# Windowed convolutional attention block with normalization, projection and residual convolutions

A Trainium2 kernel in raw Bass, and a series of changes to it. Each change is traced through the code, then its result is given.

For each of four images the kernel normalizes the input per channel, builds query, key and value by a split half-precision convolution, applies layer normalization, and runs biased softmax attention on window pairs. A projection adds into `xr`, and two convolutions with a GELU between them, followed by residual adds, give the output. The sync queue moves data, while the tensor, scalar, vector and gpsimd engines each run the same software-pipelined `step` sequence over 32 pairs, with stages offset by the index `i`. Two-, four- and eight-deep buffers in SBUF and fixed PSUM tensors carry values between engines. Every cross-engine order comes from semaphores; in the image loop their running counts are compared with expressions in the image, row, pair and tile numbers.

## The inputs

The reference program's inputs, by name, type and shape:

~~~text
x: float32 [4, 32, 128, 128]
L0_conv_qw: float32 [32, 32, 3, 3]
L0_conv_qb: float32 [32]
L0_conv_kw: float32 [32, 32, 3, 3]
L0_conv_kb: float32 [32]
L0_conv_vw: float32 [32, 32, 3, 3]
L0_conv_vb: float32 [32]
L0_conv_gq: float32 [128]
L0_conv_bq: float32 [128]
L0_conv_gk: float32 [128]
L0_conv_bk: float32 [128]
L0_conv_gv: float32 [128]
L0_conv_bv: float32 [128]
L0_conv_bias_table: float32 [225, 8]
L0_conv_proj_w: float32 [128, 128]
L0_conv_proj_b: float32 [128]
L0_conv_c1w: float32 [32, 32, 3, 3]
L0_conv_c1b: float32 [32]
L0_conv_c2w: float32 [32, 32, 3, 3]
L0_conv_c2b: float32 [32]
~~~

## The kernel

This version passes the check below.

~~~python
from contextlib import ExitStack
import numpy as np
import concourse.bass as bass
from concourse import mybir
F32 = mybir.dt.float32
F16 = mybir.dt.float16
BF16 = mybir.dt.bfloat16
ALU = mybir.AluOpType
ACT = mybir.ActivationFunctionType
AX = mybir.AxisListType
RMAX = bass.bass_isa.ReduceOp.max
P = 128
B, C, IMG = 4, 32, 128
WIN = 16
TS = WIN // 2
TOK = TS * TS
E = 4 * C
HEADS = 8
HD = E // HEADS
HP = HEADS // 2
NROW = IMG // WIN
NWIN = IMG // WIN
PAIRS = NROW * NWIN // 2
G = IMG // 2
NT = G * G
HALO = TS + 1
QKV = 3 * E
VW = 2 * HD + 1
GN_EPS = 1e-5
LN_EPS = 1e-5
SCALE = (C // HEADS) ** -0.5
XN_UP = 64.0
W_TOP = 16.0
QK_TOP = 8192.0
LN_BOUND = float(E) ** 0.5
GQ, BQ, GK, BK, EVEN, ODD, GV, BV, PB, C1B, C2B = range(11)
NVEC = 11
T1R = 5
T1N = (G + 1) // T1R
T2R = 8
T2N = G // T2R
def conv_attention(nc, x_al, x_sh, mask, wqkv, bqkv, bias_t, proj_t, vecs, w1, w2, ident, sel_mean, sel_ones, tok_ident, out):
    with ExitStack() as ctx:
        def sb(name, shape, dt=F32):
            return ctx.enter_context(nc.sbuf_tensor(name, shape, dt))
        def psum(name, shape, dt=F32):
            return ctx.enter_context(nc.psum_tensor(name, shape, dt))
        def sem(name):
            return ctx.enter_context(nc.semaphore(name))
        y_ps = [psum(f"y_ps{i}", [P, 512]) for i in range(2)]
        t_ps = psum("t_ps", [P, 2, 2, P])
        s_ps = psum("s_ps", [P, 2, 512])
        pt_ps = psum("pt_ps", [P, HP, P])
        o_ps = psum("o_ps", [P, HP, 2, VW])
        ox_ps = psum("ox_ps", [P, 512])
        vec = sb("vec", [P, NVEC])
        idf = sb("idf", [P, P])
        selm = sb("selm", [P, P])
        tokid = sb("tokid", [P, TOK])
        maskt = sb("maskt", [P, HALO * HALO])
        ones_f = sb("ones_f", [P, P])
        ones_b = sb("ones_b", [P, P], BF16)
        wst = sb("wst", [P, 4, QKV])
        w_hi = sb("w_hi", [P, 4, QKV], F16)
        w_lo = sb("w_lo", [P, 4, QKV], F16)
        bst = sb("bst", [P, QKV])
        b_parts = sb("b_parts", [P, QKV], BF16)
        b_tmp = sb("b_tmp", [P, QKV], BF16)
        biasS = sb("biasS", [P, 2, HP * TOK])
        projw = sb("projw", [P, P])
        projg = sb("projg", [P, P])
        w1s = sb("w1s", [P, 4, P])
        w2s = sb("w2s", [P, 4, P])
        amax = sb("amax", [P, 8])
        amax_all = sb("amax_all", [P, 8])
        cw = sb("cw", [P, 3])
        sw = sb("sw", [P, 3])
        eps_y = sb("eps_y", [P, 3])
        cqk = sb("cqk", [P, 4])
        qk_aff = sb("qk_aff", [P, 4])
        s_inv = sb("s_inv", [P, 1])
        neg_half = sb("neg_half", [P, 4])
        pbias = sb("pbias", [P, 1])
        wait_slot = sb("wait_slot", [P, 1])
        xst = sb("xst", [P, NT])
        gst = sb("gst", [P, 8, 6])
        gmv = sb("gmv", [P, 2])
        gm = sb("gm", [P, 8])
        maskr = sb("maskr", [P, HALO * HALO])
        xr = sb("xr", [P, G + 2, G + 2])
        hgrid = sb("hgrid", [P, G + 1, G + 1])
        xf = [sb(f"xf{i}", [P, 512]) for i in range(2)]
        yt = [sb(f"yt{i}", [P, 512]) for i in range(2)]
        xs = [sb(f"xs{i}", [P, NWIN, HALO * HALO]) for i in range(2)]
        xnf = [sb(f"xnf{i}", [P, NWIN, HALO * HALO]) for i in range(2)]
        x_hi = [sb(f"x_hi{i}", [P, 4, NWIN * TOK], F16) for i in range(2)]
        x_lo = [sb(f"x_lo{i}", [P, 4, NWIN * TOK], F16) for i in range(2)]
        ot = [sb(f"ot{i}", [P, 512]) for i in range(2)]
        ln_st = [sb(f"ln_st{i}", [P, 3, 6]) for i in range(2)]
        ln_mv = [sb(f"ln_mv{i}", [P, 3, 2]) for i in range(2)]
        ln_ve = [sb(f"ln_ve{i}", [P, 3]) for i in range(2)]
        ln_rs = [sb(f"ln_rs{i}", [P, 3]) for i in range(2)]
        ln_nm = [sb(f"ln_nm{i}", [P, 3]) for i in range(2)]
        ln_nr = [sb(f"ln_nr{i}", [P, 3]) for i in range(2)]
        qk_n = [sb(f"qk_n{i}", [P, 2, P]) for i in range(2)]
        v_bd = [sb(f"v_bd{i}", [P, HP, 2, VW]) for i in range(8)]
        sc = [sb(f"sc{i}", [P, HP, 2, TOK]) for i in range(4)]
        mx = [sb(f"mx{i}", [P, HP, 2]) for i in range(2)]
        pt = [sb(f"pt{i}", [P, HP, P]) for i in range(2)]
        rs = [sb(f"rs{i}", [P, HP, 2]) for i in range(2)]
        on = [sb(f"on{i}", [P, 2, 2, HP, HD]) for i in range(2)]
        qk_t = [sb(f"qk_t{i}", [P, 2, 2 * P]) for i in range(2)]
        q_hi = [sb(f"q_hi{i}", [P, 4, 2, TOK], F16) for i in range(2)]
        q_lo = [sb(f"q_lo{i}", [P, 4, 2, TOK], F16) for i in range(2)]
        k_hi = [sb(f"k_hi{i}", [P, 2 * P], F16) for i in range(2)]
        k_lo = [sb(f"k_lo{i}", [P, 2 * P], F16) for i in range(2)]
        loaded_consts = sem("loaded_consts")
        setup_dve = sem("setup_dve")
        setup_pool = sem("setup_pool")
        setup_act = sem("setup_act")
        setup_pe = sem("setup_pe")
        weights_ready = sem("weights_ready")
        loaded_xst = sem("loaded_xst")
        loaded_xs = [sem(f"loaded_xs{i}") for i in range(2)]
        gn_chain = sem("gn_chain")
        gn_pe = sem("gn_pe")
        gn_dve = sem("gn_dve")
        gn_pool = sem("gn_pool")
        image_scaled = sem("image_scaled")
        xr_begun = sem("xr_begun")
        xn_done = sem("xn_done")
        xhi_done = sem("xhi_done")
        xlo_done = sem("xlo_done")
        conv_done = sem("conv_done")
        ln_stats = sem("ln_stats")
        ln_moments = sem("ln_moments")
        ln_var_eps = sem("ln_var_eps")
        ln_scales = sem("ln_scales")
        ln_qk = sem("ln_qk")
        ln_v = sem("ln_v")
        tr_done = sem("tr_done")
        qkt_done = sem("qkt_done")
        qk_hi_done = sem("qk_hi_done")
        qk_split = sem("qk_split")
        scores_done = sem("scores_done")
        biased = sem("biased")
        maxed = sem("maxed")
        shifted = sem("shifted")
        exped = sem("exped")
        ptr_done = sem("ptr_done")
        pt_copied = sem("pt_copied")
        pv_done = sem("pv_done")
        sums_inv = sem("sums_inv")
        normed = sem("normed")
        ot_done = sem("ot_done")
        ot_copied = sem("ot_copied")
        proj_done = sem("proj_done")
        xr_added = sem("xr_added")
        c1_done = sem("c1_done")
        gelu_done = sem("gelu_done")
        h_border = sem("h_border")
        c2_done = sem("c2_done")
        xf_loaded = [sem(f"xf_loaded{i}") for i in range(2)]
        res_added = sem("res_added")
        ln_pow = sem("ln_pow")
        h_rows = sem("h_rows")
        scores_bank = sem("scores_bank")
        y_ready = sem("y_ready")
        stored = [sem(f"stored{i}") for i in range(2)]
        NCONST = 13
        BODY, BODIES = 8, 2
        PROLOGUE = range(-6, BODY)
        EPILOGUE = range(BODY * (1 + BODIES), PAIRS + 4)
        head_pair = [hp for bank in range(2) for hp in range(bank, HP, 2)]
        c_ps = [y_ps[0][:, :], y_ps[1][:, :], s_ps[:, 0, :], s_ps[:, 1, :]]
        def steps(e, b, step):
            for i in PROLOGUE:
                step(i, b * PAIRS, b * (PAIRS // 2), b * NROW, b * (NROW // 2), 0)
            with e.Fori(0, BODIES) as t:
                for i in range(BODY, 2 * BODY):
                    step(i, b * PAIRS + t * BODY, b * (PAIRS // 2) + t * (BODY // 2), b * NROW + t * (BODY // 4),
                         b * (NROW // 2) + t * (BODY // 8), t * (BODY // 4))
            for i in EPILOGUE:
                step(i, b * PAIRS, b * (PAIRS // 2), b * NROW, b * (NROW // 2), 0)
        def at_offset(t, a):
            return t[:, a, :].rearrange("p (w i j) -> p w i j", w=NWIN, i=TS)
        def shifted_groups(t, a):
            g = t[:, :, :].rearrange("p w (i j) -> p w i j", i=HALO)
            return g[:, :, a // 2:a // 2 + TS, a % 2:a % 2 + TS]
        def has(n):
            return 0 <= n < PAIRS
        block = ctx.enter_context(nc.Block())
        @block.sync
        def _(sp):
            for dst, src in ((vec, vecs), (idf, ident), (selm, sel_mean), (ones_f, sel_ones), (tokid, tok_ident),
                             (maskt, mask), (wst, wqkv), (bst, bqkv), (biasS, bias_t), (projw, proj_t),
                             (w1s, w1), (w2s, w2)):
                full = tuple(slice(None) for _ in dst.shape)
                sp.dma_start(dst[full], src).then_inc(loaded_consts, 16)
            with sp.Fori(0, B) as b:
                sp.wait_ge(xr_begun, b)
                sp.dma_start(xst[:, :], x_al[b]).then_inc(loaded_xst, 16)
                for r in range(NROW):
                    if r >= 2:
                        sp.wait_ge(xn_done, b * NROW + (r - 1))
                    else:
                        sp.wait_ge(xn_done, b * NROW)
                    sp.dma_start(xs[r % 2][:, :, :], x_sh[b, :, r, :].rearrange("p (w t) -> p w t", w=NWIN)).then_inc(
                        loaded_xs[r % 2], 16)
                for t in range(T2N):
                    if t >= 2:
                        sp.wait_ge(res_added, b * T2N + (t - 1))
                    else:
                        sp.wait_ge(res_added, b * T2N)
                    sp.dma_start(xf[t % 2][:, :], x_al[b, :, 512 * t:512 * (t + 1)]).then_inc(xf_loaded[t % 2], 16)
                    if t >= 1:
                        sp.wait_ge(y_ready, b * T2N + t)
                        sp.dma_start(out[b, :, 512 * (t - 1):512 * t], yt[(t - 1) % 2][:, :]).then_inc(
                            stored[(t - 1) % 2], 16)
                sp.wait_ge(y_ready, b * T2N + T2N)
                sp.dma_start(out[b, :, 512 * (T2N - 1):], yt[(T2N - 1) % 2][:, :]).then_inc(stored[(T2N - 1) % 2], 16)
            for i in range(2):
                sp.wait_ge(stored[i], 16 * B * T2N // 2)
        @block.vector
        def _(v):
            n = [0]
            def link(ins):
                n[0] += 1
                ins.then_inc(setup_dve, 1)
                v.wait_ge(setup_dve, n[0])
            v.memset(neg_half[:, :], -0.5)
            v.memset(xr[:, :, :], 0.0)
            v.memset(b_parts[:, :], 0.0)
            for t in v_bd:
                v.memset(t[:, :, :, :], 0.0)
            for t in on:
                v.memset(t[:, :, :, :, :], 0.0)
            link(v.memset(hgrid[:, :, :], 0.0))
            for t in v_bd:
                v.memset(t[0:64, :, 0, VW - 1:VW], 1.0)
                v.memset(t[64:128, :, 1, VW - 1:VW], 1.0)
            v.wait_ge(loaded_consts, 16 * 12)
            for t in range(3):
                v.tensor_reduce(amax[:, t:t + 1], wst[:, :, E * t:E * (t + 1)], AX.XY, ALU.max,
                                apply_absolute_value=True)
            for j in range(4):
                ins = v.tensor_reduce(amax[:, 3 + j:4 + j], vec[:, j:j + 1], AX.X, ALU.max, apply_absolute_value=True)
            link(ins)
            v.tensor_copy(ones_b[:, :], ones_f[:, :]).then_inc(weights_ready, 1)
            v.wait_ge(setup_pool, 1)
            link(v.tensor_scalar(sw[:, :], amax_all[:, 0:3], 1e-15, None, ALU.max))
            link(v.reciprocal(cw[:, :], sw[:, :]))
            link(v.tensor_scalar(sw[:, :], cw[:, :], W_TOP, None, ALU.mult))
            link(v.tensor_scalar(cw[:, :], sw[:, :], XN_UP, None, ALU.mult))
            link(v.tensor_tensor(eps_y[:, :], cw[:, :], cw[:, :], ALU.mult))
            link(v.tensor_scalar(eps_y[:, :], eps_y[:, :], LN_EPS, None, ALU.mult))
            for j in range(2):
                g0 = 3 + 2 * j
                link(v.tensor_scalar(cqk[:, j:j + 1], amax_all[:, g0:g0 + 1], LN_BOUND, 1e-15, ALU.mult, ALU.max))
                link(v.tensor_tensor(cqk[:, 2 + j:3 + j], cqk[:, j:j + 1], amax_all[:, g0 + 1:g0 + 2], ALU.add))
            link(v.reciprocal(cqk[:, 0:2], cqk[:, 2:4]))
            link(v.tensor_scalar(cqk[:, 0:2], cqk[:, 0:2], QK_TOP, None, ALU.mult))
            for j in range(2):
                link(v.tensor_scalar(qk_aff[:, 2 * j:2 * j + 2], vec[:, 2 * j:2 * j + 2], cqk[:, j:j + 1], None,
                                     ALU.mult))
            link(v.tensor_tensor(s_inv[:, :], cqk[:, 2:3], cqk[:, 3:4], ALU.mult))
            link(v.tensor_scalar(s_inv[:, :], s_inv[:, :], SCALE / (QK_TOP * QK_TOP), None, ALU.mult))
            for t in range(3):
                cols = slice(E * t, E * (t + 1))
                link(v.tensor_scalar(wst[:, :, cols], wst[:, :, cols], sw[:, t:t + 1], None, ALU.mult))
                link(v.tensor_scalar(bst[:, cols], bst[:, cols], cw[:, t:t + 1], None, ALU.mult))
            link(v.tensor_copy(w_hi[:, :, :], wst[:, :, :]))
            link(v.tensor_tensor(w_lo[:, :, :], wst[:, :, :], w_hi[:, :, :], ALU.subtract))
            for j in range(3):
                link(v.tensor_copy(b_tmp[:, :], bst[:, :]))
                link(v.tensor_copy(b_parts[32 * j:32 * j + 32, :], b_tmp[32 * j:32 * j + 32, :]))
                link(v.tensor_tensor(bst[:, :], bst[:, :], b_tmp[:, :], ALU.subtract))
            link(v.tensor_scalar(projg[:, :], projw[:, :], vec[:, GV:GV + 1], None, ALU.mult))
            v.wait_ge(setup_pe, 1)
            link(v.tensor_tensor(pbias[:, :], ox_ps[:, 0:1], vec[:, PB:PB + 1], ALU.add))
            v.tensor_copy(amax[:, 0:1], amax_all[:, 0:1]).then_inc(weights_ready, 1)
            with v.Fori(0, B) as b:
                v.wait_ge(loaded_xst, 16 * b + 16)
                for j in range(8):
                    ins = v.bn_stats(gst[:, j, :], xst[:, 512 * j:512 * (j + 1)])
                ins.then_inc(gn_chain, 1)
                v.wait_ge(gn_chain, b * 7 + 1)
                v.tensor_copy(wait_slot[:, :], vec[:, 0:1])
                v.bn_aggr(gmv[:, :], gst[:, :, :]).then_inc(gn_dve, 1)
                v.wait_ge(gn_pe, b * 2 + 1)
                v.tensor_copy(gm[:, 0:1], ox_ps[:, 0:1]).then_inc(gn_chain, 1)
                v.wait_ge(gn_chain, b * 7 + 2)
                v.tensor_tensor(gm[:, 1:2], gmv[:, 0:1], gm[:, 0:1], ALU.subtract).then_inc(gn_chain, 1)
                v.wait_ge(gn_chain, b * 7 + 3)
                v.scalar_tensor_tensor(gm[:, 2:3], gm[:, 1:2], gm[:, 1:2], gmv[:, 1:2], ALU.mult, ALU.add).then_inc(
                    gn_dve, 1)
                v.wait_ge(gn_pe, b * 2 + 2)
                v.tensor_scalar(gm[:, 3:4], ox_ps[:, 0:1], GN_EPS, None, ALU.add).then_inc(gn_dve, 1)
                v.wait_ge(gn_pool, b + 1)
                v.tensor_scalar(maskr[:, :], maskt[:, :], gm[:, 4:5], XN_UP, ALU.mult, ALU.mult).then_inc(gn_chain, 1)
                v.tensor_tensor(gm[:, 5:6], gm[:, 0:1], gm[:, 4:5], ALU.mult).then_inc(gn_chain, 1)
                v.wait_ge(gn_chain, b * 7 + 5)
                v.tensor_tensor(gm[:, 6:7], pbias[:, :], gm[:, 5:6], ALU.subtract).then_inc(gn_chain, 1)
                v.wait_ge(gn_chain, b * 7 + 6)
                v.tensor_scalar(xr[:, 1:G + 1, 1:G + 1], xst[:, :].rearrange("p (i j) -> p i j", i=G),
                                gm[:, 4:5], gm[:, 6:7], ALU.mult, ALU.add).then_inc(xr_begun, 1)
                v.tensor_copy(gm[:, 7:8], gm[:, 6:7]).then_inc(gn_chain, 1)
                def step(i, p0, h0, r0, rr0, row0):
                    if i % 4 == 2 and (i + 6) // 4 < NROW:
                        r = (i + 6) // 4
                        v.wait_ge(loaded_xs[r % 2], (rr0 + (r // 2 + 1)) * 16)
                        if r >= 2:
                            v.wait_ge(xlo_done, r0 + (r - 1))
                        v.scalar_tensor_tensor(
                            xnf[r % 2][:, :, :], xs[r % 2][:, :, :], gm[:, 0:1],
                            maskr[:, :].unsqueeze(1).to_broadcast([P, NWIN, HALO * HALO]),
                            ALU.subtract, ALU.mult).then_inc(xn_done, 1)
                    if has(i + 4):
                        m = i + 4
                        v.wait_ge(conv_done, p0 + (m + 1))
                        if m >= 2:
                            v.wait_ge(ln_scales, p0 + (m - 1))
                        for t in range(3):
                            ins = v.bn_stats(ln_st[m % 2][:, t, :], y_ps[m % 2][:, E * t:E * (t + 1)])
                        ins.then_inc(ln_stats, 1)
                        v.wait_ge(ln_stats, p0 + (m + 1))
                        v.tensor_copy(wait_slot[:, :], vec[:, 0:1])
                        for t in range(3):
                            ins = v.bn_aggr(ln_mv[m % 2][:, t, :], ln_st[m % 2][:, t, :])
                        ins.then_inc(ln_moments, 1)
                    if i % 2 == 1 and has(i + 1):
                        h = (i + 1) // 2
                        v.wait_ge(qkt_done, h0 + (h + 1))
                        if h >= 2:
                            v.wait_ge(scores_done, p0 + (2 * h - 2))
                        for par in range(2):
                            v.tensor_scalar(q_hi[h % 2][:, :, par, :],
                                            qk_t[h % 2][:, 0, :].rearrange("p (w t) -> p w t", w=4), vec[:, EVEN + par:EVEN + par + 1], None, ALU.mult)
                        v.tensor_copy(k_hi[h % 2][:, :], qk_t[h % 2][:, 1, :]).then_inc(qk_hi_done, 1)
                        v.wait_ge(qk_hi_done, h0 + (h + 1))
                        for par in range(2):
                            v.scalar_tensor_tensor(q_lo[h % 2][:, :, par, :],
                                                   qk_t[h % 2][:, 0, :].rearrange("p (w t) -> p w t", w=4),
                                                   vec[:, EVEN + par:EVEN + par + 1], q_hi[h % 2][:, :, par, :],
                                                   ALU.mult, ALU.subtract)
                        v.tensor_tensor(k_lo[h % 2][:, :], qk_t[h % 2][:, 1, :], k_hi[h % 2][:, :],
                                        ALU.subtract).then_inc(qk_split, 1)
                    if i % 4 == 3 and i >= 7:
                        r = (i - 7) // 4
                        v.wait_ge(proj_done, r0 + (r + 1))
                        rows = xr[:, bass.ds((row0 + r) * TS + 1, TS), 1:G + 1].rearrange("p i (w j) -> p w i j", w=NWIN)
                        v.tensor_tensor(rows, rows, ox_ps[:, :].rearrange("p (w i j) -> p w i j", w=NWIN, i=TS),
                                        ALU.add).then_inc(xr_added, 1)
                    if has(i):
                        v.wait_ge(scores_done, p0 + (i + 1))
                        if i >= 4:
                            v.wait_ge(ptr_done, p0 + (i - 3))
                        v.scalar_tensor_tensor(sc[i % 4][:, :, :, :].rearrange("p (a h) w k -> p a (h w k)", a=2),
                                               s_ps[:, :, 0:256], s_inv[:, 0:1], biasS[:, :, :],
                                               ALU.mult, ALU.add).then_inc(biased, 1)
                        v.wait_ge(biased, p0 + (i + 1))
                        if i >= 2:
                            v.wait_ge(shifted, p0 + (i - 1))
                        v.tensor_reduce(mx[i % 2][:, :, :], sc[i % 4][:, :, :, :], AX.X, ALU.max).then_inc(maxed, 1)
                    if has(i - 2):
                        m = i - 2
                        v.wait_ge(pv_done, p0 + (m + 1))
                        v.reciprocal(rs[m % 2][:, :, :], o_ps[:, :, :, VW - 1]).then_inc(sums_inv, 1)
                        v.wait_ge(sums_inv, p0 + (m + 1))
                        if m >= 2:
                            v.wait_ge(ot_done, p0 + (m - 1))
                        for par in range(2):
                            q = slice(64 * par, 64 * par + 64)
                            ins = v.tensor_tensor(
                                on[m % 2][q, :, par, :, :],
                                o_ps[q, :, :, HD * par:HD * (par + 1)].rearrange("p h w d -> p w h d"),
                                rs[m % 2][q, :, :].rearrange("p h w -> p w h").unsqueeze(3).to_broadcast(
                                    [64, 2, HP, HD]),
                                ALU.mult)
                        ins.then_inc(normed, 1)
                steps(v, b, step)
                v.wait_ge(gelu_done, b * T1N + T1N)
                v.memset(hgrid[64:128, 0:1, :], 0.0)
                v.memset(hgrid[0:64, G:G + 1, :], 0.0).then_inc(h_rows, 1)
                v.wait_ge(h_rows, b + 1)
                for q in range(4):
                    out_of = 0 if q % 2 else G
                    ins = v.memset(hgrid[32 * q:32 * q + 32, :, out_of:out_of + 1], 0.0)
                ins.then_inc(h_border, 1)
                for t in range(T2N):
                    v.wait_ge(c2_done, b * T2N + (t + 1))
                    v.wait_ge(stored[t % 2], (b * (T2N // 2) + t // 2) * 16)
                    v.scalar_tensor_tensor(yt[t % 2][:, :].rearrange("p (i j) -> p i j", i=T2R),
                                           c_ps[t % 4].rearrange("p (i j) -> p i j", i=T2R), vec[:, C2B:C2B + 1],
                                           xr[:, 1 + T2R * t:1 + T2R * (t + 1), 1:G + 1],
                                           ALU.add, ALU.add).then_inc(res_added, 1)
                    v.wait_ge(res_added, b * T2N + (t + 1))
                    v.wait_ge(xf_loaded[t % 2], (b * (T2N // 2) + (t // 2 + 1)) * 16)
                    v.tensor_tensor(yt[t % 2][:, :], yt[t % 2][:, :], xf[t % 2][:, :], ALU.add).then_inc(y_ready, 1)
        @block.gpsimd
        def _(pool):
            pool.wait_ge(setup_dve, 2)
            pool.partition_all_reduce(amax_all[:, 0:7], amax[:, 0:7], P, RMAX).then_inc(setup_pool, 1)
            pool.wait_ge(weights_ready, 2)
            with pool.Fori(0, B) as b:
                pool.wait_ge(gn_dve, b * 3 + 3)
                pool.tensor_tensor(gm[:, 4:5], gm[:, 3:4], neg_half[:, 0:1], ALU.pow).then_inc(gn_pool, 1)
                def step(i, p0, h0, r0, rr0, row0):
                    if i % 4 == 2 and (i + 6) // 4 < NROW:
                        r = (i + 6) // 4
                        pool.wait_ge(xhi_done, r0 + (r + 1))
                        if r >= 2:
                            pool.wait_ge(conv_done, p0 + (4 * r - 4))
                        for a in range(4):
                            ins = pool.tensor_tensor(at_offset(x_lo[r % 2], a), shifted_groups(xnf[r % 2], a),
                                                     at_offset(x_hi[r % 2], a), ALU.subtract)
                        ins.then_inc(xlo_done, 1)
                    if has(i + 4):
                        m = i + 4
                        j = m % 2
                        pool.wait_ge(ln_moments, p0 + (m + 1))
                        if m >= 2:
                            pool.wait_ge(ln_v, p0 + (m - 1))
                        pool.tensor_tensor(ln_ve[j][:, :], ln_mv[j][:, :, 1], eps_y[:, :], ALU.add)
                        pool.tensor_scalar(ln_nm[j][:, :], ln_mv[j][:, :, 0], -1.0, None, ALU.mult).then_inc(
                            ln_var_eps, 1)
                        pool.wait_ge(ln_var_eps, p0 + (m + 1))
                        pool.tensor_tensor(ln_rs[j][:, :], ln_ve[j][:, :], neg_half[:, 0:3], ALU.pow).then_inc(
                            ln_pow, 1)
                        pool.wait_ge(ln_pow, p0 + (m + 1))
                        pool.tensor_tensor(ln_nr[j][:, :], ln_nm[j][:, :], ln_rs[j][:, :], ALU.mult).then_inc(
                            ln_scales, 1)
                    if has(i):
                        pool.wait_ge(maxed, p0 + (i + 1))
                        pool.tensor_tensor(sc[i % 4][:, :, :, :], sc[i % 4][:, :, :, :],
                                           mx[i % 2][:, :, :].unsqueeze(3).to_broadcast([P, HP, 2, TOK]),
                                           ALU.subtract).then_inc(shifted, 1)
                steps(pool, b, step)
        @block.scalar
        def _(act):
            act.wait_ge(weights_ready, 2)
            with act.Fori(0, B) as b:
                def step(i, p0, h0, r0, rr0, row0):
                    if i % 4 == 2 and (i + 6) // 4 < NROW:
                        r = (i + 6) // 4
                        act.wait_ge(xn_done, r0 + (r + 1))
                        if r >= 2:
                            act.wait_ge(conv_done, p0 + (4 * r - 4))
                        for a in range(4):
                            ins = act.activation(at_offset(x_hi[r % 2], a), shifted_groups(xnf[r % 2], a), ACT.Copy)
                        ins.then_inc(xhi_done, 1)
                    if i % 2 == 1 and has(i + 1):
                        h = (i + 1) // 2
                        act.wait_ge(tr_done, p0 + (2 * h + 2))
                        if h >= 2:
                            act.wait_ge(qk_split, h0 + (h - 1))
                        for t in range(2):
                            ins = act.activation(qk_t[h % 2][:, t, :], t_ps[:, t, :, :].rearrange("p a n -> p (a n)"),
                                                 ACT.Identity, scale=qk_aff[:, 2 * t:2 * t + 1],
                                                 bias=qk_aff[:, 2 * t + 1:2 * t + 2])
                        ins.then_inc(qkt_done, 1)
                    if has(i + 4):
                        m = i + 4
                        j = m % 2
                        act.wait_ge(ln_scales, p0 + (m + 1))
                        if m >= 2:
                            act.wait_ge(tr_done, p0 + (m - 1))
                        for t in range(2):
                            ins = act.activation(qk_n[j][:, t, :], y_ps[j][:, E * t:E * (t + 1)], ACT.Identity,
                                                 scale=ln_rs[j][:, t:t + 1], bias=ln_nr[j][:, t:t + 1])
                        ins.then_inc(ln_qk, 1)
                        if m >= 8:
                            act.wait_ge(pv_done, p0 + (m - 7))
                        for w in range(2):
                            q = slice(64 * w, 64 * w + 64)
                            ins = act.activation(
                                v_bd[m % 8][q, :, w, 0:2 * HD],
                                y_ps[j][q, 2 * E:3 * E].rearrange("p (h d) -> p h d", h=HP), ACT.Identity,
                                scale=ln_rs[j][q, 2:3], bias=ln_nr[j][q, 2:3])
                        ins.then_inc(ln_v, 1)
                    if has(i):
                        act.wait_ge(shifted, p0 + (i + 1))
                        act.activation(sc[i % 4][:, :, :, :], sc[i % 4][:, :, :, :], ACT.Exp).then_inc(exped, 1)
                    if has(i - 1):
                        m = i - 1
                        act.wait_ge(ptr_done, p0 + (m + 1))
                        if m >= 2:
                            act.wait_ge(pv_done, p0 + (m - 1))
                        act.activation(pt[m % 2][:, :, :], pt_ps[:, :, :], ACT.Copy).then_inc(pt_copied, 1)
                    if i % 4 == 2 and i >= 6:
                        r = (i - 6) // 4
                        act.wait_ge(ot_done, p0 + (4 * r + 4))
                        if r >= 2:
                            act.wait_ge(proj_done, r0 + (r - 1))
                        act.activation(ot[r % 2][:, :], ox_ps[:, :], ACT.Copy).then_inc(ot_copied, 1)
                steps(act, b, step)
                for t in range(T1N):
                    act.wait_ge(c1_done, b * T1N + (t + 1))
                    act.activation(hgrid[:, T1R * t:T1R * (t + 1), :],
                                   c_ps[t % 4][:, 0:T1R * (G + 1)].rearrange("p (i j) -> p i j", i=T1R), ACT.Gelu,
                                   bias=vec[:, C1B:C1B + 1]).then_inc(gelu_done, 1)
        @block.tensor
        def _(pe):
            pe.wait_ge(loaded_consts, 16 * 12)
            pe.matmul(ox_ps[:, 0:1], projw[:, :], vec[:, BV:BV + 1], start=True, stop=True).then_inc(setup_pe, 1)
            pe.wait_ge(weights_ready, 2)
            with pe.Fori(0, B) as b:
                pe.wait_ge(gn_dve, b * 3 + 1)
                pe.matmul(ox_ps[:, 0:1], selm[:, :], gmv[:, 0:1], start=True, stop=True).then_inc(gn_pe, 1)
                pe.wait_ge(gn_dve, b * 3 + 2)
                pe.matmul(ox_ps[:, 0:1], selm[:, :], gm[:, 2:3], start=True, stop=True).then_inc(gn_pe, 1)
                def step(i, p0, h0, r0, rr0, row0):
                    if has(i + 4):
                        m = i + 4
                        r, s = m // 4, m % 4
                        if s == 0:
                            pe.wait_ge(xhi_done, r0 + (r + 1))
                            pe.wait_ge(xlo_done, r0 + (r + 1))
                        if m >= 2:
                            pe.wait_ge(ln_v, p0 + (m - 1))
                        else:
                            pe.wait_ge(res_added, b * T2N)
                        y = y_ps[m % 2][:, 0:QKV]
                        pe.matmul(y, ones_b[0:96, :], b_parts[0:96, :], start=True, stop=False)
                        for a in range(4):
                            for xx, ww in ((x_hi, w_hi), (x_hi, w_lo), (x_lo, w_hi)):
                                ins = pe.matmul(y, xx[r % 2][:, a, P * s:P * (s + 1)], ww[:, a, :],
                                                start=False, stop=(a == 3 and xx is x_lo))
                        ins.then_inc(conv_done, 1)
                    if i % 4 == 3 and i >= 7:
                        r = (i - 7) // 4
                        pe.wait_ge(ot_copied, r0 + (r + 1))
                        pe.matmul(ox_ps[:, :], projg[:, :], ot[r % 2][:, :], start=True, stop=True).then_inc(
                            proj_done, 1)
                    if has(i + 3):
                        m = i + 3
                        pe.wait_ge(ln_qk, p0 + (m + 1))
                        if m % 2 == 0 and m >= 2:
                            pe.wait_ge(qkt_done, h0 + m // 2)
                        for t in range(2):
                            ins = pe.transpose(t_ps[:, t, m % 2, :], qk_n[m % 2][:, t, :], idf[:, :])
                        ins.then_inc(tr_done, 1)
                    if has(i):
                        h = i // 2
                        pe.wait_ge(qk_split, h0 + (h + 1))
                        if i >= 1:
                            pe.wait_ge(biased, p0 + i)
                        for hp in range(HP):
                            rows = slice(32 * hp, 32 * hp + 32)
                            if hp >= 2:
                                pe.wait_ge(scores_bank, (p0 + i) * 2 + (hp - 1))
                            for w in range(2):
                                tok = slice(P * (i % 2) + TOK * w, P * (i % 2) + TOK * (w + 1))
                                c0 = (hp // 2) * 128 + TOK * w
                                for n, (qq, kk) in enumerate(((q_hi, k_hi), (q_hi, k_lo), (q_lo, k_hi))):
                                    ins = pe.matmul(s_ps[:, hp % 2, c0:c0 + TOK], qq[h % 2][rows, 2 * (i % 2) + w, :, :].rearrange("p a t -> p (a t)"),
                                                    kk[h % 2][rows, tok], start=(n == 0), stop=(n == 2))
                            if hp < 2:
                                ins.then_inc(scores_bank, 1)
                        ins.then_inc(scores_done, 1)
                    if has(i - 1):
                        m = i - 1
                        pe.wait_ge(exped, p0 + (m + 1))
                        if m >= 1:
                            pe.wait_ge(pt_copied, p0 + m)
                        for g in range(HP):
                            ins = pe.transpose(pt_ps[:, g, :], sc[m % 4][:, g, :, :].rearrange("p w k -> p (w k)"),
                                               idf[:, :])
                        ins.then_inc(ptr_done, 1)
                    if has(i - 2):
                        m = i - 2
                        pe.wait_ge(pt_copied, p0 + (m + 1))
                        if m >= 1:
                            pe.wait_ge(normed, p0 + m)
                        for g in range(HP):
                            ins = pe.matmul(o_ps[:, g, :, :].rearrange("p w d -> p (w d)"), pt[m % 2][:, g, :],
                                            v_bd[m % 8][:, g, :, :].rearrange("p w d -> p (w d)"),
                                            start=True, stop=True)
                        ins.then_inc(pv_done, 1)
                    if has(i - 3):
                        m = i - 3
                        pe.wait_ge(normed, p0 + (m + 1))
                        if m % 4 == 0 and m >= 4:
                            pe.wait_ge(xr_added, r0 + m // 4)
                        for w in range(2):
                            c0 = P * (m % 4) + TOK * w
                            ins = pe.matmul(ox_ps[:, c0:c0 + TOK], on[m % 2][:, w, :, :, :].rearrange(
                                "p a h d -> p (a h d)"), tokid[:, :], start=True, stop=True)
                        ins.then_inc(ot_done, 1)
                steps(pe, b, step)
                pe.wait_ge(xr_added, b * NROW + NROW)
                pe.wait_ge(ln_v, b * PAIRS + PAIRS)
                pe.wait_ge(biased, b * PAIRS + PAIRS)
                for t in range(T1N):
                    if t >= 4:
                        pe.wait_ge(gelu_done, b * T1N + (t - 3))
                    for a in range(4):
                        ay, ax = a // 2, a % 2
                        ins = pe.matmul(c_ps[t % 4][:, 0:T1R * (G + 1)], w1s[:, a, :],
                                        xr[:, T1R * t + ay:T1R * (t + 1) + ay, ax:ax + G + 1],
                                        start=(a == 0), stop=(a == 3))
                    ins.then_inc(c1_done, 1)
                pe.wait_ge(h_border, b + 1)
                for t in range(T2N):
                    if t >= 4:
                        pe.wait_ge(res_added, b * T2N + (t - 3))
                    for a in range(4):
                        ay, ax = a // 2, a % 2
                        ins = pe.matmul(c_ps[t % 4], w2s[:, a, :],
                                        hgrid[:, T2R * t + ay:T2R * (t + 1) + ay, ax:ax + G],
                                        start=(a == 0), stop=(a == 3))
                    ins.then_inc(c2_done, 1)
def _phases(n):
    p = np.arange(P)
    return p // (2 * C), p // C % 2, p % C
def _group_weights(w, e_out, shift):
    py, px, ci = _phases(P)
    oy, ox, co = e_out
    wp = np.zeros((P, 4, len(co)), w.dtype)
    for a in range(4):
        ky = (2 * (a // 2) + shift[0] * py[:, None] + shift[1] * oy[None, :] + shift[2]) + 0 * co[None, :]
        kx = (2 * (a % 2) + shift[0] * px[:, None] + shift[1] * ox[None, :] + shift[2]) + 0 * co[None, :]
        ok = (ky >= 0) & (ky < 3) & (kx >= 0) & (kx < 3)
        k, m = np.nonzero(ok)
        wp[k, a, m] = w[co[m], ci[k], ky[k, m], kx[k, m]]
    return wp
def kernel(**inputs):
    import concourse.bacc as _bacc
    from concourse.bass_utils import run_bass_kernel_spmd as _run
    arrays, outputs = _lay_out(inputs)
    nc = _bacc.Bacc("TRN2", target_bir_lowering=False, num_devices=1)
    args = {n: nc.dram_tensor(f"in_{n}_dram", a.shape, mybir.dt.from_np(a.dtype), kind="ExternalInput").ap()
            for n, a in arrays.items()}
    out = nc.dram_tensor("out_0_dram", (B, P, NT), F32, kind="ExternalOutput").ap()
    conv_attention(nc, out=out, **args)
    r = _run(nc, [{f"in_{n}_dram": a for n, a in arrays.items()}], core_ids=[0])
    y = r.results[0]["out_0_dram"].reshape(B, 2, 2, C, G, G)
    return np.ascontiguousarray(y.transpose(0, 3, 4, 1, 5, 2)).reshape(B, C, IMG, IMG)
def _lay_out(inputs):
    g = {k.replace("L0_conv_", ""): np.asarray(v) for k, v in inputs.items()}
    x = g["x"]
    xp = x.reshape(B, C, G, 2, G, 2).transpose(0, 3, 5, 1, 2, 4)
    x_al = np.ascontiguousarray(xp).reshape(B, P, NT)
    win = xp.reshape(B, 2, 2, C, NROW, TS, NWIN, TS)
    x_sh = np.zeros((B, 2, 2, C, NROW, NWIN, HALO, HALO), x.dtype)
    mask = np.zeros((2, 2, C, HALO, HALO), np.float32)
    for py in range(2):
        for px in range(2):
            x_sh[:, py, px, :, :, :, py:py + TS, px:px + TS] = win[:, py, px].transpose(0, 1, 2, 4, 3, 5)
            mask[py, px, :, py:py + TS, px:px + TS] = 1.0
    x_sh = x_sh.reshape(B, P, NROW, NWIN * HALO * HALO)
    mask = mask.reshape(P, HALO * HALO)
    e = np.arange(E)
    e_nat = (e // 2 % 2, e % 2, e // 4)
    order = [hp for bank in range(2) for hp in range(bank, HP, 2)]
    e_v = np.concatenate([e[2 * HD * hp:2 * HD * (hp + 1)] for hp in order])
    r_v = np.concatenate([e[HD * (2 * hp + par):HD * (2 * hp + par + 1)] for par in range(2) for hp in order])
    e_ph = _phases(P)
    e_m = e_ph[2] * 4 + e_ph[0] * 2 + e_ph[1]
    nat_v = tuple(a[e_v] for a in e_nat)
    wqkv = np.concatenate([_group_weights(g["qw"], e_nat, (-1, -1, 1)), _group_weights(g["kw"], e_nat, (-1, -1, 1)),
                           _group_weights(g["vw"], nat_v, (-1, -1, 1))], axis=2)
    bqkv = np.concatenate([g["qb"][e_nat[2]], g["kb"][e_nat[2]], g["vb"][nat_v[2]]])
    bqkv = np.ascontiguousarray(np.broadcast_to(bqkv, (P, QKV)))
    w1 = _group_weights(g["c1w"], e_ph, (1, 1, -1))
    w2 = _group_weights(g["c2w"], e_ph, (-1, -1, 1))
    pos = np.stack(np.meshgrid(np.arange(TS), np.arange(TS), indexing="ij")).reshape(2, -1)
    rel = pos[:, :, None] - pos[:, None, :] + TS - 1
    full = g["bias_table"][rel[0] * (2 * TS - 1) + rel[1]]
    bias_t = np.stack([full[:, :, [2 * hp + par for hp in order]] for par in range(2)])
    bias_t = np.broadcast_to(bias_t.transpose(0, 1, 3, 2)[:, :, :, None, :], (2, TOK, HP, 2, TOK))
    bias_t = np.ascontiguousarray(bias_t).reshape(P, 2, HP * TOK)
    proj_t = np.ascontiguousarray(g["proj_w"][e_m][:, r_v].T)
    even = (e // HD % 2 == 0).astype(np.float32)
    vecs = np.stack([g["gq"], g["bq"], g["gk"], g["bk"], even, 1 - even, g["gv"][r_v], g["bv"][r_v],
                     g["proj_b"][e_m], g["c1b"][e_ph[2]], g["c2b"][e_ph[2]]], axis=1)
    ident = np.eye(P, dtype=np.float32)
    sel_mean = (e[:, None] % C == e[None, :] % C).astype(np.float32) / 4
    sel_ones = np.zeros((P, P), np.float32)
    sel_ones[[0, 32, 64]] = 1.0
    tok_ident = np.tile(np.eye(TOK, dtype=np.float32), (2, 1))
    arrays = dict(x_al=x_al, x_sh=x_sh, mask=mask, wqkv=wqkv, bqkv=bqkv, bias_t=bias_t, proj_t=proj_t, vecs=vecs,
                  w1=w1, w2=w2, ident=ident, sel_mean=sel_mean, sel_ones=sel_ones, tok_ident=tok_ident)
    return {k: np.ascontiguousarray(v) for k, v in arrays.items()}, None
~~~

## The check

Each version is built for the chip and then run in the instruction-level simulator with its race detector on. The run must end, and the outputs must be finite and agree with the reference within bounds. A version can fail by a data race (a PSUM bank conflict among them), a semaphore race, a deadlock, NaN or inf, wrong values, a read of memory that it has not written, or a refusal by the build. The simulator fills memory that was never written with NaN and refuses most reads of bytes that still belong to an earlier tile.

## Change 1, to the kernel above

~~~diff
--- before.py
+++ after.py
@@ -443,7 +443,7 @@
                 def step(i, p0, h0, r0, rr0, row0):
                     if i % 4 == 2 and (i + 6) // 4 < NROW:
                         r = (i + 6) // 4
-                        act.wait_ge(xn_done, r0 + (r + 1))
+                        act.wait_ge(xn_done, r0 + (r + 1) + 1)
                         if r >= 2:
                             act.wait_ge(conv_done, p0 + (4 * r - 4))
                         for a in range(4):
~~~

The scalar engine's wait on `xn_done` before its copies of `xnf` into `x_hi` is raised by one, to `r0 + (r + 1) + 1`. Two things are to be checked: whether the vector engine can write row `r + 1` of `xnf` without first waiting on a `conv_done` that needs row `r` of `x_hi`, and whether `xn_done` reaches the count asked for at the last row of the last image.

`PROLOGUE` starts at `i = -6`, where the vector engine writes row 0 of `xnf` and `xn_done` becomes 1. It writes row 1 at `i = -2`. Between the two, at `i = -4`, `has(i + 4)` holds with `m = 0`, and the engine stops at `v.wait_ge(conv_done, p0 + (m + 1))`, which asks for 1. The tensor engine gives that increment only after `pe.wait_ge(xhi_done, r0 + (r + 1))`, also for 1. `xhi_done` rises after the scalar engine's copies of row 0, and those now wait for `xn_done` at 2. The second increment stands behind the vector engine's `conv_done` wait, so the circle vector, tensor, scalar, vector is closed. The gpsimd engine is held on `xhi_done` too.

At the far end, `xn_done` is incremented once per row, `B * NROW` = 32 times in all. For row 7 of image 3 the wait asks for 24 + 8 + 1 = 33. This is a second wait that cannot be met, but the circle closes at row 0 of image 0, so it is met first and the kernel deadlocks.

Verdict: it deadlocks.

Result: the version deadlocked.

~~~text
DeadlockException: Deadlock detected!
simulate(): machine quiescent with 20 timeline(s) still parked — deadlock:
  core 0 I-1314: parked on SemWait { wait: SyncWait { sync_type: semaphore, id: 116, ant_name: Some("xhi_done"), wait_mode: sem_ge_reg, wait_value: None, wait_reg: Some("Pool_tmp_1311") }, receive_overhead_ns: 35 }
  core 0 I-1315: parked on DeviceAcquire { device: Engine { engine: Pool, component: WAIT_STAGE }, role: OTHER, parts: DeviceParts { mask: 65535, mode: 0 } }
  core 0 I-1316: parked on DeviceAcquire { device: Engine { engine: Pool, component: WAIT_STAGE }, role: OTHER, parts: DeviceParts { mask: 65535, mode: 0 } }
  core 0 I-1317: parked on DeviceAcquire { device: Engine { engine: Pool, component: WAIT_STAGE }, role: OTHER, parts: DeviceParts { mask: 65535, mode: 0 } }
[cut]
~~~

## Change 2, to the kernel above

~~~diff
--- before.py
+++ after.py
@@ -389,7 +389,7 @@
                 ins.then_inc(h_border, 1)
                 for t in range(T2N):
                     v.wait_ge(c2_done, b * T2N + (t + 1))
-                    v.wait_ge(stored[t % 2], (b * (T2N // 2) + t // 2) * 16)
+                    v.wait_ge(stored[t % 2], (b * (T2N // 2) + t // 2 + 1) * 16)
                     v.scalar_tensor_tensor(yt[t % 2][:, :].rearrange("p (i j) -> p i j", i=T2R),
                                            c_ps[t % 4].rearrange("p (i j) -> p i j", i=T2R), vec[:, C2B:C2B + 1],
                                            xr[:, 1 + T2R * t:1 + T2R * (t + 1), 1:G + 1],
~~~

The vector engine's wait on `stored[t % 2]` before the first add into `yt[t % 2]` now asks for one more completed store. Two things are to be checked: whether `stored[t % 2]` can reach 16 at `b = 0`, `t = 0` before any `y_ready` increment, and whether at later tiles every store counted by the wait can be issued by the sync queue before that tile's add.

`stored[0]` is incremented only by the sync queue's stores of even tiles. The store of tile 0 is issued in the queue's trip `t = 1`, behind `sp.wait_ge(y_ready, b * T2N + t)`, which asks for 1 when `b = 0`. `y_ready` is incremented only by the second add of a tile, and for tile 0 that add stands after the changed wait, which asks for (0 + 0 + 1) * 16 = 16. The vector engine therefore waits for the store of tile 0, the sync queue waits for `y_ready` at 1, and `y_ready` waits for the vector engine. The circle is closed with `stored[0]` at 0. The tensor engine runs four tiles ahead and stops at `t = 4`, where it wants `res_added` at 1.

At a later tile the wait counts `b * 4 + t // 2 + 1` stores on `stored[t % 2]`. The last of those is the store of tile `t` itself, which needs `y_ready` at `b * 8 + t + 1` and so that tile's second add. Every tile has the same circle, and the kernel deadlocks at the first.

Verdict: it deadlocks.

Result: the version deadlocked.

~~~text
DeadlockException: Deadlock detected!
simulate(): machine quiescent with 46 timeline(s) still parked — deadlock:
  core 0 I-1229: parked on SemWait { wait: SyncWait { sync_type: semaphore, id: 154, ant_name: Some("stored0"), wait_mode: sem_ge_reg, wait_value: None, wait_reg: Some("DVE_tmp_382") }, receive_overhead_ns: 7 }
  core 0 I-1231: parked on DeviceAcquire { device: Engine { engine: DVE, component: WAIT_STAGE }, role: OTHER, parts: DeviceParts { mask: 65535, mode: 0 } }
  core 0 I-1306: parked on SemWait { wait: SyncWait { sync_type: semaphore, id: 111, ant_name: Some("gn_dve"), wait_mode: sem_ge_reg, wait_value: None, wait_reg: Some("Pool_tmp_1303") }, receive_overhead_ns: 35 }
[cut]
~~~

## Change 3, to the kernel above

~~~diff
--- before.py
+++ after.py
@@ -198,29 +198,29 @@
                 full = tuple(slice(None) for _ in dst.shape)
                 sp.dma_start(dst[full], src).then_inc(loaded_consts, 16)
             with sp.Fori(0, B) as b:
-                sp.wait_ge(xr_begun, b)
+                sp.wait_ge(xr_begun, b + 1)
                 sp.dma_start(xst[:, :], x_al[b]).then_inc(loaded_xst, 16)
                 for r in range(NROW):
                     if r >= 2:
-                        sp.wait_ge(xn_done, b * NROW + (r - 1))
+                        sp.wait_ge(xn_done, b * NROW + r)
                     else:
-                        sp.wait_ge(xn_done, b * NROW)
+                        sp.wait_ge(xn_done, b * NROW + 1)
                     sp.dma_start(xs[r % 2][:, :, :], x_sh[b, :, r, :].rearrange("p (w t) -> p w t", w=NWIN)).then_inc(
                         loaded_xs[r % 2], 16)
                 for t in range(T2N):
                     if t >= 2:
-                        sp.wait_ge(res_added, b * T2N + (t - 1))
+                        sp.wait_ge(y_ready, b * T2N + (t - 1) + 1)
                     else:
-                        sp.wait_ge(res_added, b * T2N)
+                        sp.wait_ge(y_ready, b * T2N + 1)
                     sp.dma_start(xf[t % 2][:, :], x_al[b, :, 512 * t:512 * (t + 1)]).then_inc(xf_loaded[t % 2], 16)
                     if t >= 1:
-                        sp.wait_ge(y_ready, b * T2N + t)
+                        sp.wait_ge(y_ready, b * T2N + t + 1)
                         sp.dma_start(out[b, :, 512 * (t - 1):512 * t], yt[(t - 1) % 2][:, :]).then_inc(
                             stored[(t - 1) % 2], 16)
-                sp.wait_ge(y_ready, b * T2N + T2N)
+                sp.wait_ge(y_ready, b * T2N + T2N + 1)
                 sp.dma_start(out[b, :, 512 * (T2N - 1):], yt[(T2N - 1) % 2][:, :]).then_inc(stored[(T2N - 1) % 2], 16)
             for i in range(2):
-                sp.wait_ge(stored[i], 16 * B * T2N // 2)
+                sp.wait_ge(stored[i], 16 * B * T2N // 2 + 16)
         @block.vector
         def _(v):
             n = [0]
@@ -228,9 +228,13 @@
                 n[0] += 1
                 ins.then_inc(setup_dve, 1)
                 v.wait_ge(setup_dve, n[0])
-            v.memset(neg_half[:, :], -0.5)
+            v.memset(neg_half[:, :], -0.5).then_inc(xr_begun, 1)
+            v.memset(wait_slot[:, :], 0.0).then_inc(xn_done, 1)
+            v.memset(s_inv[:, :], 0.0).then_inc(res_added, 1)
+            v.memset(pbias[:, :], 0.0).then_inc(y_ready, 1)
+            v.memset(maskr[:, :], 0.0).then_inc(stored[0], 16)
+            v.memset(gm[:, :], 0.0).then_inc(stored[1], 16)
             v.memset(xr[:, :, :], 0.0)
-            v.memset(b_parts[:, :], 0.0)
             for t in v_bd:
                 v.memset(t[:, :, :, :], 0.0)
             for t in on:
@@ -389,12 +393,12 @@
                 ins.then_inc(h_border, 1)
                 for t in range(T2N):
                     v.wait_ge(c2_done, b * T2N + (t + 1))
-                    v.wait_ge(stored[t % 2], (b * (T2N // 2) + t // 2) * 16)
+                    v.wait_ge(stored[t % 2], (b * (T2N // 2) + t // 2 + 1) * 16)
                     v.scalar_tensor_tensor(yt[t % 2][:, :].rearrange("p (i j) -> p i j", i=T2R),
                                            c_ps[t % 4].rearrange("p (i j) -> p i j", i=T2R), vec[:, C2B:C2B + 1],
                                            xr[:, 1 + T2R * t:1 + T2R * (t + 1), 1:G + 1],
                                            ALU.add, ALU.add).then_inc(res_added, 1)
-                    v.wait_ge(res_added, b * T2N + (t + 1))
+                    v.wait_ge(res_added, b * T2N + (t + 1) + 1)
                     v.wait_ge(xf_loaded[t % 2], (b * (T2N // 2) + (t // 2 + 1)) * 16)
                     v.tensor_tensor(yt[t % 2][:, :], yt[t % 2][:, :], xf[t % 2][:, :], ALU.add).then_inc(y_ready, 1)
         @block.gpsimd
@@ -443,7 +447,7 @@
                 def step(i, p0, h0, r0, rr0, row0):
                     if i % 4 == 2 and (i + 6) // 4 < NROW:
                         r = (i + 6) // 4
-                        act.wait_ge(xn_done, r0 + (r + 1))
+                        act.wait_ge(xn_done, r0 + (r + 1) + 1)
                         if r >= 2:
                             act.wait_ge(conv_done, p0 + (4 * r - 4))
                         for a in range(4):
@@ -519,7 +523,7 @@
                         if m >= 2:
                             pe.wait_ge(ln_v, p0 + (m - 1))
                         else:
-                            pe.wait_ge(res_added, b * T2N)
+                            pe.wait_ge(res_added, b * T2N + 1)
                         y = y_ps[m % 2][:, 0:QKV]
                         pe.matmul(y, ones_b[0:96, :], b_parts[0:96, :], start=True, stop=False)
                         for a in range(4):
@@ -603,7 +607,7 @@
                 pe.wait_ge(h_border, b + 1)
                 for t in range(T2N):
                     if t >= 4:
-                        pe.wait_ge(res_added, b * T2N + (t - 3))
+                        pe.wait_ge(res_added, b * T2N + (t - 3) + 1)
                     for a in range(4):
                         ay, ax = a // 2, a % 2
                         ins = pe.matmul(c_ps[t % 4], w2s[:, a, :],
~~~

Six setup memsets pre-increment `xr_begun`, `xn_done`, `res_added`, `y_ready` and both `stored`, waits rise to match, the `xf` loads wait on `y_ready`, and `b_parts` loses its memset. Two things are to be checked: whether every wait on these semaphores still stands for the same completed work, and whether all of `b_parts[0:96, :]` is written before the bias matmul reads it.

The six early increments come from vector memsets ahead of the image loop: 1 each, and 16 on each `stored`. Every remaining wait on `xr_begun`, `xn_done` and `res_added` gains 1. The waits on `stored` gain 16, the last one asking for 256 + 16 = 272. The `y_ready` waits before stores gain 1. Less the memset, each counts the same work. An `xf` load for `t >= 2` asks for `b * 8 + t`, hence `t - 1` second adds of this image, so tile `t - 2` has finished reading `xf[t % 2]`. Of the sync queue's work, that add needs an `xf` load issued two trips earlier and stores issued at least three trips earlier, so no circle arises. `s_inv`, `pbias`, `maskr` and `gm` receive their computed values before those values are read.

The copies into `b_parts[32 * j:32 * j + 32, :]` for `j` in 0 to 2 fill partitions 0 to 95 across all 384 columns. The bias matmul reads exactly `b_parts[0:96, :]`. Each copy is passed through `link`, and `weights_ready` reaches 2 only afterwards, which `pe.wait_ge(weights_ready, 2)` requires. Partitions 96 to 127 have no reader.

Verdict: it passes the check.

Result: the version passed the check.

## Change 4, to the kernel above

~~~diff
--- before.py
+++ after.py
@@ -603,7 +603,7 @@
                 pe.wait_ge(h_border, b + 1)
                 for t in range(T2N):
                     if t >= 4:
-                        pe.wait_ge(res_added, b * T2N + (t - 3))
+                        pe.wait_ge(res_added, b * T2N + (t - 3) + 1)
                     for a in range(4):
                         ay, ax = a // 2, a % 2
                         ins = pe.matmul(c_ps[t % 4], w2s[:, a, :],
~~~

In the second convolution the tensor engine's wait on `res_added` for `t >= 4` asks for one more finished add. Two things are to be checked: whether `res_added` can reach `b * T2N + (t - 3) + 1` from tiles whose matmuls are already issued, and whether the add that reads `c_ps[t % 4]` for tile `t - 4` is finished when tile `t` overwrites it.

For `t` from 4 to 7 the wait now asks for `b * 8 + t - 2`, which is the first adds of tiles 0 to `t - 3` of this image. The matmuls of tile `t - 3` were issued three trips earlier, and their `c2_done` count is the one the vector engine asks for at that tile. Its waits for the sync queue's work on the way are `xf_loaded` through tile `t - 4` and `stored` through the store of tile `t - 5`. The sync queue issues those on `res_added` and `y_ready` counts of tiles no later than `t - 5`. Nothing in the chain needs tile `t`, so the count is reached while tiles `t - 2` and `t - 1` may still be outstanding.

`c_ps` has four entries, so tile `t` overwrites what tile `t - 4` used. In this loop the only reader of that entry is the tile's first add, which gives increment `b * 8 + t - 3`. The vector engine waits on `res_added` after each first add before going on, so the increments come in tile order. A count of `b * 8 + t - 2` includes that add, and the read is finished before the overwrite.

Verdict: it passes the check.

Result: the version passed the check.

## Change 5, on top of change 3

~~~diff
--- before.py
+++ after.py
@@ -198,7 +198,7 @@
                 full = tuple(slice(None) for _ in dst.shape)
                 sp.dma_start(dst[full], src).then_inc(loaded_consts, 16)
             with sp.Fori(0, B) as b:
-                sp.wait_ge(xr_begun, b + 1)
+                sp.wait_ge(xr_begun, b)
                 sp.dma_start(xst[:, :], x_al[b]).then_inc(loaded_xst, 16)
                 for r in range(NROW):
                     if r >= 2:
~~~

The sync queue's wait on `xr_begun` before loading `xst` returns to `b`, while the setup memset still increments that semaphore once. Two things are to be checked: whether the vector engine's last read of `xst` for image `b - 1` is finished when the load for image `b` starts, and whether the `y_ready` wait before the preceding image's last store orders that read before the load.

`xst` is read by eight `bn_stats` and last by the `v.tensor_scalar` that writes `xr` and increments `xr_begun`. With the setup memset counting 1, `sp.wait_ge(xr_begun, b)` asks for only `b - 1` images, so for image `b` it does not cover the read of image `b - 1`. At `b = 0` it asks for 0, and no earlier image has a reader of `xst`.

The other line is the sync queue's `sp.wait_ge(y_ready, b * T2N + T2N + 1)`. For image `b - 1` it asks for `8 * b + 1`: one from the memset and all `8 * b` second adds. The last of those is far behind the `xst` read in the vector engine's stream. The last increment of `y_ready` that this wait asks for comes from the second add itself, a Vector compute instruction that follows the `xst` read in the engine's in-order stream, so once it has come the `xst` read is finished. The sync queue passes its `y_ready` wait before it issues the next `xst` load, so the read is finished and the load is ordered.

Verdict: it passes the check.

Result: the version passed the check.

## Change 6, to the kernel above

~~~diff
--- before.py
+++ after.py
@@ -198,13 +198,13 @@
                 full = tuple(slice(None) for _ in dst.shape)
                 sp.dma_start(dst[full], src).then_inc(loaded_consts, 16)
             with sp.Fori(0, B) as b:
-                sp.wait_ge(xr_begun, b)
+                sp.wait_ge(xr_begun, b + 1)
                 sp.dma_start(xst[:, :], x_al[b]).then_inc(loaded_xst, 16)
                 for r in range(NROW):
                     if r >= 2:
-                        sp.wait_ge(xn_done, b * NROW + (r - 1))
+                        sp.wait_ge(xn_done, b * NROW + r)
                     else:
-                        sp.wait_ge(xn_done, b * NROW)
+                        sp.wait_ge(xn_done, b * NROW + 1)
                     sp.dma_start(xs[r % 2][:, :, :], x_sh[b, :, r, :].rearrange("p (w t) -> p w t", w=NWIN)).then_inc(
                         loaded_xs[r % 2], 16)
                 for t in range(T2N):
~~~

The sync queue's waits on `xr_begun` before the `xst` load and on `xn_done` before the `xs` loads are each raised by one. Two things are to be checked: whether `xr_begun` can reach `b + 1` before the `xst` load for image `b` is issued, and whether `xn_done` can reach `b * NROW + 1` before the first `xs` load of that image is issued.

`xr_begun` has one source, the `v.tensor_scalar` that writes `xr` from `xst`, once per image. In the vector engine's stream it stands behind `v.wait_ge(loaded_xst, 16 * b + 16)`. `loaded_xst` is raised by the `xst` load, which the sync queue issues only after `sp.wait_ge(xr_begun, b + 1)`. At `b = 0` the sync queue wants `xr_begun` at 1 while it is 0, and the vector engine wants `loaded_xst` at 16 while it is 0. Each increment stands behind the other's wait, so the circle is closed with two members. The tensor and gpsimd engines wait for `gn_dve`, and the scalar engine waits for `xn_done`, all of which come from the vector engine.

`xn_done` rises when the vector engine normalizes a row, and row 0 stands behind the wait on `loaded_xs[0]` for 16. The first `xs` load would wait for `xn_done` at `b * NROW + 1`, so row 0 would have to be normalized before it is loaded. This is a second circle of the same kind. It is not reached, because the `xst` load stands ahead of it in the sync queue. The kernel deadlocks in image 0.

Verdict: it deadlocks.

Result: the version deadlocked.

~~~text
DeadlockException: Deadlock detected!
simulate(): machine quiescent with 22 timeline(s) still parked — deadlock:
  core 0 I-1310: parked on SemWait { wait: SyncWait { sync_type: semaphore, id: 111, ant_name: Some("gn_dve"), wait_mode: sem_ge_reg, wait_value: None, wait_reg: Some("Pool_tmp_1307") }, receive_overhead_ns: 35 }
  core 0 I-1693: parked on SemWait { wait: SyncWait { sync_type: semaphore, id: 115, ant_name: Some("xn_done"), wait_mode: sem_ge_reg, wait_value: None, wait_reg: Some("Activation_tmp_1690") }, receive_overhead_ns: 8 }
  core 0 I-1694: parked on DeviceAcquire { device: Engine { engine: Activation, component: WAIT_STAGE }, role: OTHER, parts: DeviceParts { mask: 65535, mode: 0 } }
[cut]
~~~
